# A change to a kernel

A Trainium2 kernel in raw Bass. Each change is traced through the code before it is run; then its result is given, and at the end why.

## The inputs

From the reference program:

~~~python
kernel_name = 'mk_perceiver_d2_seqx_r4_1e10bf'
~~~

The reference program's inputs, by name, type and shape:

~~~text
x: float32 [8, 64, 256]
ctx_1024: float32 [8, 1601, 256]
L0_xattn_Wq: float32 [256, 256]
L0_xattn_Wk: float32 [256, 256]
L0_xattn_Wv: float32 [256, 256]
L0_xattn_Wo: float32 [256, 256]
L0_attn_Wq: float32 [256, 256]
L0_attn_Wk: float32 [256, 256]
L0_attn_Wv: float32 [256, 256]
L0_attn_Wo: float32 [256, 256]
L0_attn_bo: float32 [256]
L0_ffn_Wg: float32 [256, 256]
L0_ffn_bg: float32 [256]
L0_ffn_We: float32 [8, 256, 256]
L0_ffn_be: float32 [8, 256]
L1_xattn_Wq: float32 [256, 256]
L1_xattn_bq: float32 [256]
L1_xattn_Wk: float32 [256, 256]
L1_xattn_bk: float32 [256]
L1_xattn_Wv: float32 [256, 256]
L1_xattn_bv: float32 [256]
L1_xattn_Wo: float32 [256, 256]
L1_xattn_bo: float32 [256]
L1_attn_A: float32 [64, 64]
L1_attn_B: float32 [64, 256]
L1_attn_C: float32 [256, 64]
L1_attn_gamma: float32 [256]
L1_attn_beta: float32 [256]
L1_ffn_router_gate: float32 [8, 256]
L1_ffn_w_gate: float32 [8, 1024, 256]
L1_ffn_router_up: float32 [8, 256]
L1_ffn_w_up: float32 [8, 1024, 256]
L1_ffn_router_down: float32 [8, 1024]
L1_ffn_w_down: float32 [8, 256, 1024]
~~~

## The kernel

This version passes the check below. Parts that the changes do not touch are left out, as marked.

~~~python
from contextlib import ExitStack
import concourse.bass as bass
import numpy as np
from concourse import mybir
F32 = mybir.dt.float32
F16 = mybir.dt.float16
U32 = mybir.dt.uint32
ALU = mybir.AluOpType
ACT = mybir.ActivationFunctionType
AX = mybir.AxisListType
P = 128
D = 256
KC = D // P
B = 8
G = 2 * B
NQ = 64
T = B * NQ
TT = T // P
H = 16
DH = D // H
NP = H // 2
S = 1601
KT = -(-S // P)
HALF = (S + 1) // 2
E = 8
FI = 1024
IT = FI // P
N = 64
BANK = 512
SIDE = 64
# ... lines 31 to 33 left out
W_SCALE = 256.0
# ... lines 35 to 40 left out
QUARTERS = [(0, HALF - HALF // 2), (HALF - HALF // 2, HALF // 2), (HALF, HALF // 2), (HALF + HALF // 2, HALF // 2)]
QW = QUARTERS[0][1]
V_TILES = [range(2 * v, min(2 * v + 2, KT)) for v in range((KT + 1) // 2)]
K_UNITS, V_UNITS = 8, len(V_TILES)
# ... lines 45 to 72 left out
SSM = {0: ["out"], 1: ["s_norm"], 2: ["s_turn"], 3: ["s_u"], 4: ["s_0"], 5: ["s_1"], 6: ["s_2"], 7: ["s_3"],
       8: ["s_4"], 9: ["s_5"], 10: ["s_y"], 11: ["g_stats"], 12: ["g_norm"], 13: ["g_clean"], 14: ["m_stats"],
       15: ["m_norm"], 16: ["m_turn"], 17: ["r_logits"], 18: ["r_pick"]}
QUERIES = ["q_stats", "q_norm", "q_turn", "q_make", "q_store"]
FIRST = {(0, 0): 1, (1, 4): 2, (1, 9): 3}
# ... lines 78 to 84 stand in the diff
    for start, t in FIRST.items():
        n = at - KT * start[0] - start[1]
        if 0 <= n < len(QUERIES):
            found.append((QUERIES[n], 0, t))
    if (g, k) in STAGE_AT:
        found.append(("stage", 0, STAGE_AT[g, k]))
    if (g, k) in POWERS_AT:
        found.append(("power", 0, POWERS_AT[g, k]))
    for t in range(TT):
# ... lines 94 to 103 stand in the diff
        return units[:at - 1] + ["S", units[at - 1]] + units[at + 1:]
    return units
def round_of(name, g):
# ... lines 107 to 135 left out
    before, last = {}, {3: ("q32_done", 1)}
# ... lines 137 to 140 left out
        before[name, r] = last.get(at)
        last[at] = read_by(name, r)
# ... lines 143 to 156 left out
    last[3] = read_by("O", G - 1)
    for event in LAST:
# ... lines 159 to 171 left out
def build(nc, d, out):
    with ExitStack() as ctx:
        def sb(stack, name, shape, dt=F32):
            return stack.enter_context(nc.sbuf_tensor(name, shape, dt))
        sems = {}
        def sem(name):
            if name not in sems:
                sems[name] = ctx.enter_context(nc.semaphore(name))
            return sems[name]
        def need(eng, name, value):
            if value > 0:
# ... lines 183 to 192 stand in the diff
        ident16 = sb(ctx, "ident16", [P, P], F16)
        small = sb(ctx, "small", [P, 24])
        bias = sb(ctx, "bias", [P, 2, 2])
        rows = sb(ctx, "rows", [P, 4, D])
        sel = sb(ctx, "sel", [P, P])
        half = sb(ctx, "half", [P, 1])
# ... lines 199 to 201 left out
        rdw = sb(ctx, "rdw", [P, IT, E])
# ... lines 203 to 208 left out
        cmb = sb(ctx, "cmb", [P, 3 * TT, E])
        cmb2 = sb(ctx, "cmb2", [P, 3 * TT, E])
        SM_IOTA, SM_MIX, SM_HEAD = 2, 10, 18
# ... lines 212 to 217 left out
        xh = sb(ctx, "xh", [P, KC, P], F16)
        xl = sb(ctx, "xl", [P, KC, P], F16)
# ... lines 220 to 233 left out
        with ExitStack() as s:
            st_s = sb(s, "st_s", [N, 2, NQ])
            g_a = sb(s, "g_a", [P, D])
            g_n = sb(s, "g_n", [P, D])
            g_m = sb(s, "g_m", [P, D])
            g_z = sb(s, "g_z", [P, D])
            g_f = sb(s, "g_f", [P, D], U32)
        with ExitStack() as s:
            stage0 = sb(s, "stage0", [P, KC * 2 * D])
            q32 = sb(s, "q32", [P, 2, P])
# ... lines 244 to 249 stand in the diff
        a_w = sb(ctx, "a_w", [P, D])
        a_wT = sb(ctx, "a_wT", [P, KC, P])
# ... lines 252 to 257 left out
        with ExitStack() as s:
            c32b = sb(s, "c32b", [P, 2, HALF])
# ... lines 260 to 294 stand in the diff
        qbcur = [sb(ctx, f"qbcur{i}", [P, 2, 2, P], F16) for i in range(2)]
        mpart = sb(ctx, "mpart", [P, NP, 4])
        m32 = sb(ctx, "m32", [P, NP])
# ... lines 298 to 300 left out
        ps = ctx.enter_context(nc.psum_tensor("ps", [P, 8, BANK], F32))
        flat = ps[:, :, :].rearrange("p b c -> p (b c)")
# ... lines 303 to 308 stand in the diff
        @block.sync
        def _(sp):
            def load(dst, src, name):
                sp.dma_start(dst, src).then_inc(sem(name), 16)
            def load_ctx(n):
                b, (k0, w), kc = n // 4, HALVES[n % 4 // 2], n % 2
                if ctx_last(n) is not None:
                    sp.wait_ge(sem("clo_done"), ctx_last(n) + 1)
# ... lines 317 to 330 left out
                sp.wait_ge(sem("klo_done"), K_UNITS * r + 4 * mt + 4)
# ... lines 332 to 337 left out
                sp.wait_ge(sem("q_out"), 48 * (TT * layer + b // 2 + 1))
# ... lines 339 to 346 left out
                sp.wait_ge(sem("q_out"), 48 * (TT * layer + b // 2 + 1))
# ... lines 348 to 357 left out
                sp.wait_ge(sem("clo_done"), 4 * b + 4)
# ... lines 359 to 364 left out
                sp.wait_ge(sem("v_mm"), V_UNITS * (r - 2) + (4 if h == 0 else V_UNITS))
# ... lines 366 to 368 left out
            def event(name, layer, t):
                if name == "q_store":
                    store_queries(layer, t)
                elif name == "a_v":
                    sp.wait_ge(sem("a_v"), t + 1)
                    for n in range(2):
                        load(d["scratch"][2 * t + n].rearrange("h s c -> s h c"),
                             a_v[NQ * n:NQ * n + NQ, :].rearrange("s (h c) -> s h c", h=H), "scratch_out")
                elif name == "a_qk":
                    sp.wait_ge(sem("scratch_out"), 32 * (t + 1))
                    load(a_w[:, :], d["scratch"].rearrange("b h (q s) c -> (b h q) (s c)", q=4)[P * t:P * t + P, :],
                         "a_w_in")
# ... lines 381 to 396 left out
            sp.wait_ge(sem("clo_done"), 8)
# ... lines 398 to 400 left out
            for g in range(G):
                for k in range(KT):
# ... lines 403 to 422 left out
                    if (g, k) == (2, 0):
                        sp.wait_ge(sem("stage_lo"), STAGE_JOBS)
                        load(aw[:, :, :, :], d["aw"], "aw_in")
                        sp.wait_ge(sem("q_mm"), TT)
                        load(wq[:, :, :], d["wq"][1], "wq1_in")
                    if (g, k) == (B, 8):
                        sp.wait_ge(sem("xo_mm"), TT)
                        load(wo[:, :, :], d["wo"][1], "wo1_in")
                    if (g, k) == (B + 3, 0):
                        sp.wait_ge(sem("f_m"), TT)
                        load(rows[:, 0:2, :], d["rows"][:, 4:6, :], "gamma_in")
# ... lines 434 to 447 stand in the diff
        @block.gpsimd
        def _(pool):
            def load(dst, src, name):
                pool.dma_start(dst, src).then_inc(sem(name), 16)
            def inverse_root(i):
                pool.wait_ge(sem("var_ready"), i + 1)
                nc.gpsimd.tensor_tensor(rstd[:, :], ve[:, :], half[:, :], ALU.pow).then_inc(sem("rstd_ready"), 1)
            def klo(r, ku):
                mt, (k0, w) = ku // 4, QUARTERS[ku % 4]
# ... lines 457 to 464 stand in the diff
                          "m_stats": "m_"}[name]
                    inverse_root(stats_index(to, 1, t))
            nc.gpsimd.memset(half[:, :], -0.5).then_inc(sem("half_ready"), 1)
# ... lines 468 to 486 left out
            for g in range(G):
                for k in range(KT):
                    for name in STEP_UNITS[k]:
                        if name[0] in "KN" and has_unit(name, g):
# ... lines 491 to 498 stand in the diff
                                        ALU.subtract).then_inc(sem("ilo_done"), 1)
        @block.tensor
        def _(pe):
            def mm(o, lhsT, rhs, start, stop, shared=False):
                return nc.tensor.matmul(o, lhsT, rhs, start=start, stop=stop, skip_group_check=shared)
            def room(*unit):
                if BEFORE[unit]:
                    pe.wait_ge(sem(BEFORE[unit][0]), BEFORE[unit][1])
            def input_ready(r, h):
                if r < B:
                    pe.wait_ge(sem("clo_done"), 4 * r + 2 * h + 2)
                else:
                    for h_ in range(h + 1):
                        pe.wait_ge(sem(f"parts_in{h_}"), 32 * (r - B + 1))
# ... lines 513 to 521 left out
                last.then_inc(sem("k_mm"), 1)
# ... lines 523 to 531 left out
                last.then_inc(sem("v_mm"), 1)
# ... lines 533 to 545 left out
                last.then_inc(sem("p_mm"), 1)
# ... lines 547 to 557 left out
            def run_unit(name, r, prologue=False):
                room(name, r)
                letter, i = name[0], int(name[1:] or 0)
                o = None if letter == "O" else slot[place(name, prologue)]
                if letter in "KN":
                    k_unit(r, i, o)
                elif letter == "V":
                    v_unit(r, i, o)
                elif letter == "P":
                    p_unit(r, i, o)
                elif letter == "T":
                    t_unit(r, o)
                else:
                    o_unit(r)
            def scores(g, k):
# ... lines 573 to 577 left out
                    pe.wait_ge(sem("row_done"), g + 1)
# ... lines 579 to 581 left out
                for j in range(NP):
                    for side in range(2):
# ... lines 584 to 586 left out
                        if j == NP - 1:
                            last.then_inc(sem("main_mm"), 1)
            def weigh(g, k):
# ... lines 590 to 592 left out
                if k % 2 == 0:
                    pe.wait_ge(sem("v_done"), V_UNITS * g + k // 2 + 1)
                pe.wait_ge(sem("exp_done"), 2 * KT * g + 2 * k + 2)
                for gr in range(GROUPS):
                    for c in range(4):
                        h = 4 * gr + c
                        at = BANK * (h % 2) + NQ * (h // 2)
                        last = mm(pvb[32 * c:32 * c + VW, gr, :], v[0:n, k, h, :], p32[0:n, buf, at:at + NQ],
                                  k == 0 and gr == 0, k == KT - 1, True)
                last.then_inc(sem("pv_mm"), 1)
            def project(o, lhsT, rhs):
# ... lines 604 to 610 stand in the diff
                xT = [xnT[:, kc, :] for kc in range(KC)]
                if name.endswith("_turn"):
# ... lines 613 to 617 left out
                elif name == "out":
                    if t == 0:
                        pe.wait_ge(sem(f"wo{layer}_in"), 16)
                    pe.wait_ge(sem("oT_done"), 2 * (B * layer + 2 * t + 2))
# ... lines 622 to 675 left out
                    last.then_inc(sem("f_mm"), 1)
# ... lines 677 to 699 left out
            for g in range(G):
                for k in range(KT):
                    for name in STEP_UNITS[k]:
# ... lines 703 to 712 left out
                        else:
                            run_unit(name, round_of(name, g))
                    for name, layer, t in events(g, k):
                        event(name, layer, t)
# ... lines 717 to 755 stand in the diff
                    router_down(it - 1)
# ... lines 757 to 763 stand in the diff
                pe.wait_ge(sem("wlo_done"), w + 1)
                if e == 0:
                    pe.wait_ge(sem("ilo_done"), IT)
                    pe.wait_ge(sem("inter"), IT)
# ... lines 768 to 778 stand in the diff
        def _(act):
            def split_stage(z):
                act.wait_ge(sem(f"stage_in{z % 2}"), 16 * (z // 2 + 1) if z < 6 else 16 * 5)
                s = stage[z % 2]
                if z < 2:
                    w = s[:, :].rearrange("p (k w c) -> p k w c", k=KC, w=2)
                    nc.scalar.activation(wkh[z][:, :, :], w[:, :, 0, :], ACT.Copy, scale=W_SCALE)
                    ins = nc.scalar.activation(wvh[z][:, :, :], w[:, :, 1, :], ACT.Copy, scale=W_SCALE)
                elif z < 6:
                    ins = nc.scalar.activation(fwh[:, (z - 2) // 2, 1024 * (z % 2):1024 * (z % 2) + 1024], s[:, :],
                                               ACT.Copy, scale=W_SCALE)
                else:
                    act.wait_ge(sem("fb_clear"), 1)
                    for r in (slice(64, 65), slice(96, 97)):
                        ins = nc.scalar.activation(fb[r, 1024 * (z % 2):1024 * (z % 2) + 1024], s[r, :], ACT.Copy,
                                                   scale=W_SCALE)
                ins.then_inc(sem("stage_hi"), 1)
            def split_ctx(n):
                g, i, s = n // 4, n % 4, ctx_slot(n)
                h, kc, u = i // 2, i % 2, g % 2
# ... lines 799 to 803 left out
            def after_unit(name, r, prologue=False):
# ... lines 805 to 808 left out
                    act.wait_ge(sem("k_mm"), K_UNITS * r + i + 1)
# ... lines 810 to 817 left out
                elif letter == "V" and layer == 0:
                    kts = V_TILES[i]
                    n = TILE_ROWS[kts[0]]
                    act.wait_ge(sem("v_mm"), V_UNITS * r + i + 1)
                    need(act, "pv_mm", KT * (r - 1) + kts[-1] + 1)
                    nc.scalar.activation(v[0:n, kts[0]:kts[-1] + 1, :, 0:DH],
                                         o[0:n, 0:D * len(kts)].rearrange("p (k h d) -> p k h d", h=H, d=DH),
                                         ACT.Copy, scale=1 / W_SCALE).then_inc(sem("v_done"), 1)
                elif letter == "T":
# ... lines 827 to 829 left out
                    for side in range(2):
                        ins = nc.scalar.activation(qcur[r % 2][SIDE * side:SIDE * side + 1, :, :],
                                                   o[0:1, :].rearrange("p (j s q) -> p s j q", j=NP, s=2)[:, side],
                                                   ACT.Copy, scale=-1.0)
                    ins.then_inc(sem("row_done"), 1)
            def exps(g, k):
                n, step = TILE_ROWS[k], KT * g + k
                need(act, "pv_mm", step - PRING + 1)
                for side in range(2):
                    act.wait_ge(sem("main_mm"), 2 * step + side + 1)
                    nc.scalar.activation(p32[0:n, step % PRING, BANK * side:BANK * side + BANK], ps[0:n, side, :],
# ... lines 841 to 854 stand in the diff
                    act.wait_ge(sem("xnT_mm"), m + 1)
                    nc.scalar.activation(xnT[:, :, :], mid[:, 0:D].rearrange("p (k c) -> p k c", k=KC), ACT.Copy)\
                       .then_inc(sem("xnT_ready"), 1)
                    if name == "f_turn":
                        act.wait_ge(sem("xnT_ready"), m + 1)
                        nc.scalar.activation(xh[:, :, :], xnT[:, :, :], ACT.Copy).then_inc(sem("xh_ready"), 1)
                elif name == "q_make":
# ... lines 862 to 864 left out
                    for mt in range(2):
                        o = mid[:, P * mt:P * mt + P]
                        if layer:
                            ins = nc.scalar.activation(q32[:, mt, :], o, ACT.Identity, bias=bias[:, 0, mt:mt + 1])
                        else:
                            ins = nc.scalar.activation(q32[:, mt, :], o, ACT.Copy)
                    ins.then_inc(sem("q32_done"), 1)
# ... lines 872 to 879 left out
                    act.wait_ge(sem("q_out"), 48 * (TT + t))
# ... lines 881 to 895 left out
                elif name[:2] == "f_" and name[2:].isdigit():
                    i = int(name[2:])
                    act.wait_ge(sem("f_w"), t + 1)
                    act.wait_ge(sem("f_mm"), 4 * t + i + 1)
                    for n in range(2):
                        q = 8 * t + 2 * i + n
                        need(act, "f_add", q - 3)
                        nc.scalar.activation(f_y[:, q % 4, :], mid[:, D * n:D * n + D], ACT.Relu,
                                             scale=f_w[:, 2 * i + n:2 * i + n + 1]).then_inc(sem("f_r"), 1)
# ... lines 905 to 911 left out
                elif name == "r_logits":
                    act.wait_ge(sem("r_top"), t + 1)
                    nc.scalar.activation(pr[:, t:2 * TT:TT, 1:2], prt[:, t:2 * TT:TT, 1:2], ACT.Exp)\
# ... lines 915 to 920 stand in the diff
            split_ctx(0)
            event("q_turn", 0, 0)
# ... lines 923 to 932 left out
            for g in range(G):
                for k in range(KT):
# ... lines 935 to 938 left out
                            after_unit(name, round_of(name, g))
                    if k in CTX_STEPS and g + 2 < B:
# ... lines 941 to 984 stand in the diff
            chained = [0]
            def link(ins):
                chained[0] += 1
                ins.then_inc(sem("dve_chain"), 1)
# ... lines 989 to 996 left out
            def split_stage(z):
                dve.wait_ge(sem("stage_hi"), z + 1)
                s = stage[z % 2]
                if z < 2:
                    w = s[:, :].rearrange("p (k w c) -> p k w c", k=KC, w=2)
                    for n, (hi, lo) in enumerate(((wkh, wkl), (wvh, wvl))):
                        ins = nc.vector.scalar_tensor_tensor(lo[z][:, :, :], w[:, :, n, :], W_SCALE, hi[z][:, :, :],
# ... lines 1004 to 1018 left out
                                        ALU.subtract).then_inc(sem("clo_done"), 1)
# ... lines 1020 to 1025 left out
                    dve.wait_ge(sem("v_mm"), V_UNITS * r + i + 1)
# ... lines 1027 to 1031 left out
                        .broadcast_to([n, len(kts), H, DH]), ALU.mult, ALU.add).then_inc(sem("v_done"), 1)
# ... lines 1033 to 1037 left out
                    dve.wait_ge(sem("p_mm"), 2 * NP * r + i + 1)
# ... lines 1039 to 1042 left out
                                         AX.X).then_inc(sem("max_done"), 1)
                elif letter == "T":
                    dve.wait_ge(sem("max_done"), 2 * NP * (r + 1))
# ... lines 1046 to 1051 left out
            def divide(r, half):
                two = slice(2 * half, 2 * half + 2)
                dve.wait_ge(sem("o_mm"), r + 1)
                need(dve, "xo_mm", r // 2)
                nc.vector.reciprocal(rinv[:, two, :], mid[:, 2 * NQ * half:2 * NQ * half + 2 * NQ]
                                     .rearrange("p (g q) -> p g q", g=2)).then_inc(sem(f"o_inverse{half}"), 1)
                dve.wait_ge(sem(f"o_inverse{half}"), r + 1)
                nc.vector.tensor_tensor(oT[:, two, NQ * (r % 2):NQ * (r % 2) + NQ], osum[:, two, :],
                                        rinv[:, two, :], ALU.mult).then_inc(sem("oT_done"), 1)
            def take_sums(r):
                dve.wait_ge(sem("pv_mm"), KT * (r + 1))
                need(dve, "oT_done", 2 * r)
# ... lines 1064 to 1071 stand in the diff
                    ins = nc.vector.max(top[:, i, :], lgm[:, i, :])
                link(ins)
                for i in range(3 * TT)[which]:
                    ins = nc.vector.max_index(topi[:, i, :], top[:, i, :], lgm[:, i, :])
# ... lines 1076 to 1079 left out
            def combine(which, n):
# ... lines 1081 to 1084 left out
                for i in range(3 * TT)[which]:
                    nc.vector.tensor_scalar(cmb[:, i, :], small[:, SM_IOTA:SM_IOTA + E], topf[:, i, 0:1],
                                            pr[:, i, 0:1], ALU.is_equal, ALU.mult)
                    ins = nc.vector.tensor_scalar(cmb2[:, i, :], small[:, SM_IOTA:SM_IOTA + E], topf[:, i, 1:2],
# ... lines 1089 to 1097 left out
            def event(name, layer, t):
                xt = x[:, t % TT, :]
                if name == "out":
                    dve.wait_ge(sem("xo_mm"), TT * layer + t + 1)
                    ins = nc.vector.tensor_tensor(xt, xt, mid[:, 0:D], ALU.add)
                    ins.then_inc(sem("x_added"), 1)
                    dve.wait_ge(sem("x_added"), TT * layer + t + 1)
                    if layer:
                        link(nc.vector.tensor_tensor(xt, xt, rows[:, 2, :], ALU.add))
                    stats(xt)
                elif name in ("a_norm", "f_norm", "q_norm", "s_norm"):
                    norm(stats_index(name, layer, t), xn[:, :], xt).then_inc(sem("xn_ready"), 1)
                elif name == "m_norm":
                    norm(stats_index(name, layer, t), xm[:, t, :], xt).then_inc(sem("xn_ready"), 1)
                elif name == "stage":
                    split_stage(t)
                elif name == "w":
                    split_w(t)
                elif name == "a_v":
                    dve.wait_ge(sem("a_v_mm"), t + 1)
                    dve.wait_ge(sem("q_out"), 48 * (TT + t))
# ... lines 1119 to 1124 left out
                elif name == "a_p":
# ... lines 1126 to 1128 left out
                    for n in range(2):
                        ins = nc.vector.tensor_tensor(
# ... lines 1131 to 1206 left out
                elif name == "r_logits":
                    dve.wait_ge(sem("r_mm"), t + 1)
                    nc.vector.tensor_copy(lgm[:, t:2 * TT:TT, :], mid[:, 0:2 * E].rearrange("p (r e) -> p r e", r=2))\
                      .then_inc(sem("lgm_in"), 1)
                    dve.wait_ge(sem("lgm_in"), t + 1)
# ... lines 1212 to 1217 stand in the diff
            split_stage(0)
            split_ctx(0)
            split_ctx(1)
# ... lines 1221 to 1228 left out
            nc.vector.tensor_copy(ident16[:, :], ident[:, :]).then_inc(sem("const_ready"), 1)
# ... lines 1230 to 1237 left out
            dve.wait_ge(sem("max_done"), 2 * NP)
            nc.vector.memset(pvb, 0.0).then_inc(sem("pv_clear"), 1)
            for g in range(G):
                for k in range(KT):
# ... lines 1242 to 1246 left out
                    if k == DIVIDE_STEP and g:
                        divide(g - 1, 1)
                    if k in CTX_STEPS and g + 2 < B:
                        split_ctx(4 * (g + 2) + CTX_STEPS[k])
# ... lines 1251 to 1310 stand in the diff
            dve.wait_ge(sem("y_added"), E)
            nc.vector.nop().then_inc(sem("x_final"), 1)
# ... lines 1313 to 1368 left out
~~~

## The check

Each version is built for the chip and then run in the instruction-level simulator with its race detector on. The run must end, and the outputs must be finite and agree with the reference within bounds. A version can fail by a data race, a semaphore race, a deadlock, NaN or inf, wrong values, a read of memory that it has not written, or a refusal by the build. The simulator fills memory that was never written with NaN and refuses most reads of bytes that still belong to an earlier tile.

## Change 1, to the kernel above

~~~diff
--- before.py
+++ after.py
@@ -78,7 +78,29 @@
 STAGE_JOBS = 8
 STAGE_AT = {(0, 2): 1, (0, 6): 2, (0, 8): 3, (0, 10): 4, (0, 12): 5, (1, 1): 6, (1, 10): 7}
 POWERS_AT = {(0, 7): 0, (0, 9): 1, (0, 11): 2, (0, 12): 3, (1, 0): 4}
-SPLIT_AT = {(G - 1, 9): 0, (G - 1, 11): 1}
+SPLIT_AT = {(G - 1, 7): 0, (G - 1, 10): 1}
+X = [(0, e, 0, 2) for e in range(E)] + [(0, e, 2, 3) for e in range(E)] + [(1, e, 0, 2) for e in range(4)] + \
+    [(0, e, 3, 4) for e in range(E)] + [(1, e, 0, 2) for e in range(4, E)] + [(1, e, 2, 4) for e in range(E)]
+X_AT = {(G - 1, k): i for i, k in enumerate((2, 3, 4, 5, 6, 8, 9, 11))}
+X_FIRST = {1: 0, 2: 8, 3: 20}
+GATES = 4
+GATE_PARTS = [(n, e, 0, 2) for n in range(GATES) for e in range(E)] + [(n, e, 2, 3) for n in range(GATES) for e in range(E)]
+LAST_GATE_PARTS = [(n, e, 3, 4) for n in range(GATES) for e in range(E)]
+TAIL = ("g O x8 g g x9 g h2 l2 g out h3 x10 g g g g s_norm s_turn l3 g s_u g s_0 x11 g s_1 x12 g s_2 x13 g s_3 x14 g "
+        "s_4 x15 g s_5 x16 s_y g g g g g_stats x17 g g g g_norm g_clean m_stats x18 g g g g m_norm m_turn g x19 r_logits "
+        "g g g g g g g r_pick").split()
+for e in range(E):
+    TAIL += ["g", "g", f"x{20 + e}"]
+TAIL += ["g"] * (len(GATE_PARTS) - TAIL.count("g"))
+for n in range(len(LAST_GATE_PARTS)):
+    TAIL.append("d")
+    if n >= 7 and n % 2 and n < 31:
+        TAIL.append(f"x{28 + (n - 7) // 2}")
+    if n % E == E - 1:
+        TAIL += [f"h{GATES + n // E}", f"l{GATES + n // E}"]
+UNITS = [(0, it) for it in range(GATES)] + [(1, it) for it in range(GATES)] + \
+        [(r, it) for it in range(GATES, IT) for r in range(2)]
+W_RING = 4
 def events(g, k):
     at = KT * g + k
     found = []
@@ -94,10 +116,12 @@
         found += [(name, int(name[0] == "q"), t) for name in MID.get(at - KT * (2 * t + 2) - MID_START, [])]
     for t in range(TT - 1):
         found += [(name, 1, t) for name in SSM.get(at - KT * (B + 2 * t + 2) - MID_START, [])]
+    if (g, k) in X_AT:
+        found.append(("x", 1, X_AT[g, k]))
     if (g, k) in SPLIT_AT:
         found.append(("w", 1, SPLIT_AT[g, k]))
     return found
-LAST = [(name, 1, TT - 1) for n in sorted(SSM) for name in SSM[n]]
+LAST = [(name, 1, TT - 1) for name in TAIL if name in [m for n in SSM for m in SSM[n]]]
 def scores_first(units):
     at = units.index("S")
     if at and units[at - 1][0] in "KNV":
@@ -183,10 +207,14 @@
                 eng.wait_ge(sem(name), value)
         x = sb(ctx, "x", [P, TT, D])
         oT = sb(ctx, "oT", [P, GROUPS, P])
-        wkh = [sb(ctx, f"wkh{i}", [P, KC, D], F16) for i in range(2)]
-        wkl = [sb(ctx, f"wkl{i}", [P, KC, D], F16) for i in range(2)]
-        wvh = [sb(ctx, f"wvh{i}", [P, KC, D], F16) for i in range(2)]
-        wvl = [sb(ctx, f"wvl{i}", [P, KC, D], F16) for i in range(2)]
+        with ExitStack() as s:
+            xg = sb(s, "xg", [P, 2, 2, D])
+        wkh, wkl, wvh, wvl = [], [], [], []
+        for i in range(2):
+            wkh.append(sb(ctx, f"wkh{i}", [P, KC, D], F16))
+            wkl.append(sb(ctx, f"wkl{i}", [P, KC, D], F16))
+            wvh.append(sb(ctx, f"wvh{i}", [P, KC, D], F16))
+            wvl.append(sb(ctx, f"wvl{i}", [P, KC, D], F16))
         wq = sb(ctx, "wq", [P, KC, D])
         wo = sb(ctx, "wo", [P, GROUPS, D])
         ident = sb(ctx, "ident", [P, P])
@@ -244,6 +272,8 @@
             qh = sb(s, "qh", [P, 2, P], F16)
             ql = sb(s, "ql", [P, 2, P], F16)
             qb = sb(s, "qb", [P, 2, 2, 2, 2, NQ], F16)
+        with ExitStack() as s:
+            xm = sb(s, "xm", [P, TT, D])
         a_q = sb(ctx, "a_q", [P, DH, H, 4])
         a_k = sb(ctx, "a_k", [P, D])
         a_v = sb(ctx, "a_v", [P, D])
@@ -260,35 +290,37 @@
         with ExitStack() as s:
             stage1 = sb(s, "stage1", [P, KC * 2 * D])
         stage = [stage0, stage1]
+        xch, xcl = [], []
+        with ExitStack() as s:
+            xch.append(sb(s, "xch0", [P, E, KC, T], F16))
+            xcl.append(sb(s, "xcl0", [P, E, KC, T], F16))
         aw = sb(ctx, "aw", [P, 4, KC, D])
         wg = sb(ctx, "wg", [P, KC, D])
-        with ExitStack() as s:
-            wh = sb(s, "wh", [P, 2, KC * E * P], F16)
-            wl = sb(s, "wl", [P, 2, KC * E * P], F16)
         fwh = sb(ctx, "fwh", [P, KC, E * D], F16)
         fwl = sb(ctx, "fwl", [P, KC, E * D], F16)
-        with ExitStack() as s:
-            xm = sb(s, "xm", [P, TT, D])
         c32a = sb(ctx, "c32a", [P, 2, HALF])
         with ExitStack() as s:
             w32 = sb(s, "w32", [P, 3, KC * E * P])
         ks = [sb(ctx, "ks0", [P, NP, S], F16)]
         with ExitStack() as s:
-            xch = [sb(s, f"xch{r}", [P, E, KC, T], F16) for r in range(2)]
-            xcl = [sb(s, f"xcl{r}", [P, E, KC, T], F16) for r in range(2)]
-            xc = sb(s, "xc", [P, 2, TT, D])
+            xch.append(sb(s, "xch1", [P, E, KC, T], F16))
+            xcl.append(sb(s, "xcl1", [P, E, KC, T], F16))
+            wh = sb(s, "wh", [P, W_RING, KC * E * P], F16)
+            wl = sb(s, "wl", [P, W_RING, KC * E * P], F16)
+        ks.append(sb(ctx, "ks1", [P, NP, S], F16))
+        ch, cl = [sb(ctx, "ch0", [P, KC, S], F16)], [sb(ctx, "cl0", [P, KC, S], F16)]
+        kh = sb(ctx, "kh", [P, 2, S], F16)
+        kl = sb(ctx, "kl", [P, 2, S], F16)
+        k32 = sb(ctx, "k32", [P, 2, QW])
+        ch.append(sb(ctx, "ch1", [P, KC, S], F16))
+        cl.append(sb(ctx, "cl1", [P, KC, S], F16))
+        with ExitStack() as s:
             ih = sb(s, "ih", [P, IT, T], F16)
             il = sb(s, "il", [P, IT, T], F16)
             i32 = sb(s, "i32", [P, 2, T])
             sg = sb(s, "sg", [P, 3, T])
             ldT = sb(s, "ldT", [E, T])
-        ks.append(sb(ctx, "ks1", [P, NP, S], F16))
         c32 = [c32a[:, 0, :], c32a[:, 1, :], c32b[:, 0, :], c32b[:, 1, :]]
-        ch = [sb(ctx, f"ch{i}", [P, KC, S], F16) for i in range(2)]
-        cl = [sb(ctx, f"cl{i}", [P, KC, S], F16) for i in range(2)]
-        kh = sb(ctx, "kh", [P, 2, S], F16)
-        kl = sb(ctx, "kl", [P, 2, S], F16)
-        k32 = sb(ctx, "k32", [P, 2, QW])
         v = sb(ctx, "v", [P, KT, H, VW])
         p32 = sb(ctx, "p32", [P, PRING, H * NQ])
         qcur = [sb(ctx, f"qcur{i}", [P, NP, NQ], F16) for i in range(2)]
@@ -303,6 +335,14 @@
         slot = [flat[:, 2048:2560], flat[:, 2560:3072], flat[:, 3072:4096], flat[:, 1024:2048]]
         mid = ps[:, 3, :]
         pvb = ps[:, 2, 0:GROUPS * NQ].rearrange("p (g q) -> p g q", g=GROUPS)
+        def weight(w):
+            return d["wgu"][2 * UNITS[w][1] + UNITS[w][0]] if w < 2 * IT else d["wd"][w - 2 * IT]
+        def token_bank(i):
+            return 6 + i % 2 if i < X_FIRST[2] else i % 2
+        def gate_bank(it):
+            return 4 + it % GATES
+        def up_bank(it):
+            return 2 + it % 2
         block = ctx.enter_context(nc.Block())
         def heads_by_dim(q):
             return q.rearrange("p (a c) -> p c a", a=H).unsqueeze(3).broadcast_to([P, DH, H, 4])
@@ -434,14 +474,10 @@
                     if (g, k) == (G - 1, 1):
                         sp.wait_ge(sem("main_mm"), 2 * KT * (G - 1))
                         for w in range(3):
-                            load(w32[:, w, :], d["wgu"][w], f"w_in{w}")
-            for w in range(3, 2 * IT):
+                            load(w32[:, w, :], weight(w), f"w_in{w}")
+            for w in range(3, 2 * IT + E):
                 sp.wait_ge(sem("wlo_done"), w - 2)
-                load(w32[:, w % 3, :], d["wgu"][w], f"w_in{w % 3}")
-            for e in range(E):
-                w = 2 * IT + e
-                sp.wait_ge(sem("wlo_done"), w - 2)
-                load(w32[:, w % 3, :], d["wd"][e], f"w_in{w % 3}")
+                load(w32[:, w % 3, :], weight(w), f"w_in{w % 3}")
             sp.wait_ge(sem("x_final"), 1)
             load(out, x[:, :, :], "out_done")
             sp.wait_ge(sem("out_done"), 16)
@@ -457,8 +493,25 @@
                 pool.wait_ge(sem("khi_done"), K_UNITS * r + ku + 1)
                 nc.gpsimd.tensor_tensor(kl[:, mt, k0:k0 + w], k32[:, ku % 2, 0:w], kh[:, mt, k0:k0 + w],
                                         ALU.subtract).then_inc(sem("klo_done"), 1)
+            def scale_tokens(i):
+                r, e, t0, t1 = X[i]
+                if i == 0:
+                    pool.wait_ge(sem("k_mm"), K_UNITS * B)
+                    pool.wait_ge(sem("v_mm"), V_UNITS * B)
+                pool.wait_ge(sem("cmb_done"), t1)
+                need(pool, "xcT_mm", i - 1)
+                for t in range(t0, t1):
+                    ins = nc.gpsimd.tensor_scalar(xg[:, i % 2, t - t0, :], xm[:, t, :], cmb[:, TT * r + t, e:e + 1], None,
+                                                  ALU.mult)
+                ins.then_inc(sem("xg_ready"), 1)
             def event(name, layer, t):
-                if name == "q_stats":
+                if name == "r_pick" and t in X_FIRST:
+                    for i in range(2):
+                        scale_tokens(X_FIRST[t] + i)
+                elif name == "x" and t + 2 < len(X) and t + 2 - X_FIRST[2] not in (0, 1) and \
+                        t + 2 - X_FIRST[3] not in (0, 1):
+                    scale_tokens(t + 2)
+                elif name == "q_stats":
                     inverse_root(t)
                 elif name in ("out", "a_x", "f_end", "g_stats", "m_stats"):
                     to = {"out": "s_" if layer else "a_", "a_x": "f_", "f_end": "q_", "g_stats": "g_",
@@ -491,8 +544,11 @@
                             klo(round_of(name, g), int(name[1]))
                     for name, layer, t in events(g, k):
                         event(name, layer, t)
-            for name, layer, t in LAST:
-                event(name, layer, t)
+            for item in TAIL:
+                if item[0] == "x":
+                    event("x", 1, int(item[1:]))
+                else:
+                    event(item, 1, TT - 1)
             for it in range(IT):
                 pool.wait_ge(sem("ihi_done"), it + 1)
                 nc.gpsimd.tensor_tensor(il[:, it, :], i32[:, it % 2, :], ih[:, it, :],
@@ -604,7 +660,37 @@
                 for kc in range(KC):
                     last = mm(o, lhsT[kc], rhs[kc], kc == 0, kc == KC - 1)
                 return last
+            def transpose_tokens(i):
+                r, e, t0, t1 = X[i]
+                if i == 0:
+                    pe.wait_ge(sem("max_done"), 2 * NP * G)
+                    pe.wait_ge(sem("row_done"), G)
+                elif i == X_FIRST[2]:
+                    pe.wait_ge(sem("exp_done"), 2 * KT * G)
+                pe.wait_ge(sem("xg_ready"), i + 1)
+                need(pe, "xcl_ready", i - 1)
+                for t in range(t1 - t0):
+                    for kc in range(KC):
+                        o = ps[:, token_bank(i), P * (2 * kc + t):P * (2 * kc + t) + P]
+                        last = nc.tensor.transpose(o, xg[:, i % 2, t, P * kc:P * kc + P], ident[:, :])
+                last.then_inc(sem("xcT_mm"), 1)
+            def gate_part(n, e, t0, t1):
+                if e == 0 and t0 == 0:
+                    pe.wait_ge(sem("wlo_done"), n + 1)
+                    if n == 0:
+                        pe.wait_ge(sem("v_done"), V_UNITS * G)
+                if n == 0:
+                    pe.wait_ge(sem("xcl_ready"), X.index((0, e, t0, t1)) + 1)
+                tokens = slice(P * t0, P * t1)
+                for kc in range(KC):
+                    c = (kc * E + e) * P
+                    for m, (a, b_) in enumerate(((wh, xch), (wh, xcl), (wl, xch))):
+                        last = mm(ps[:, gate_bank(n), tokens], a[:, n, c:c + P], b_[0][:, e, kc, tokens],
+                                  e == 0 and kc == 0 and m == 0, e == E - 1 and kc == KC - 1 and m == 2)
+                return last
             def event(name, layer, t):
+                if name == "x":
+                    transpose_tokens(t)
                 if not event_read_by(name, layer, t):
                     return
                 room(name, layer, t)
@@ -717,39 +803,37 @@
             for k in range(2):
                 for kt in WEIGH_AT[k]:
                     weigh(G - 1, kt)
-            run_unit("O", G - 1)
-            for name, layer, t in LAST:
-                event(name, layer, t)
-            def scaled_transposes(i):
-                pe.wait_ge(sem(f"xc_ready{i % 2}"), i // 2 + 1)
-                if i >= 2:
-                    pe.wait_ge(sem("xcl_ready"), i - 1)
-                for t in range(TT):
-                    for kc in range(KC):
-                        last = nc.tensor.transpose(ps[:, 4 + 2 * (i % 2) + kc, P * t:P * t + P],
-                                                   xc[:, i % 2, t, P * kc:P * kc + P], ident[:, :])
-                last.then_inc(sem("xcT_mm"), 1)
+            parts, last_parts = iter(GATE_PARTS), iter(LAST_GATE_PARTS)
+            for item in TAIL:
+                if item == "O":
+                    run_unit("O", G - 1)
+                elif item == "g":
+                    gate_part(*next(parts))
+                elif item == "d":
+                    n, e, t0, t1 = next(last_parts)
+                    last = gate_part(n, e, t0, t1)
+                    if e == E - 1:
+                        last.then_inc(sem("gu_mm"), 1)
+                elif item[0] == "x":
+                    event("x", 1, int(item[1:]))
+                else:
+                    event(item, 1, TT - 1)
             def router_down(it):
                 pe.wait_ge(sem("inter"), it + 1)
-                last = mm(ps[0:E, 4, :], rdw[:, it, :], i32[:, it % 2, :], it == 0, it == IT - 1)
+                last = mm(ps[0:E, 1, :], rdw[:, it, :], i32[:, it % 2, :], it == 0, it == IT - 1)
                 last.then_inc(sem("rd_mm"), 1)
-            scaled_transposes(0)
-            scaled_transposes(1)
-            for w in range(2 * IT):
-                it, r = w // 2, w % 2
-                bank = 2 * (it % 2) + r
-                if it >= 2:
-                    pe.wait_ge(sem("inter"), it - 1)
+            for w in range(GATES, 2 * IT):
+                r, it = UNITS[w]
+                bank = up_bank(it) if r else gate_bank(it)
+                need(pe, "inter", it - 1 if r else it - GATES + 1)
                 pe.wait_ge(sem("wlo_done"), w + 1)
                 for e in range(E):
-                    if it == 0:
-                        pe.wait_ge(sem("xcl_ready"), E * r + e + 1)
-                        if E * r + e + 2 < 2 * E:
-                            scaled_transposes(E * r + e + 2)
+                    if w == GATES:
+                        pe.wait_ge(sem("xcl_ready"), X.index((1, e, 2, 4)) + 1)
                     for kc in range(KC):
                         c = (kc * E + e) * P
                         for n, (a, b_) in enumerate(((wh, xch), (wh, xcl), (wl, xch))):
-                            last = mm(ps[:, bank, :], a[:, w % 2, c:c + P], b_[r][:, e, kc, :],
+                            last = mm(ps[:, bank, :], a[:, w % W_RING, c:c + P], b_[r][:, e, kc, :],
                                       e == 0 and kc == 0 and n == 0, e == E - 1 and kc == KC - 1 and n == 2)
                 last.then_inc(sem("gu_mm"), 1)
                 if r == 1 and it >= 1:
@@ -757,7 +841,7 @@
             router_down(IT - 1)
             pe.wait_ge(sem("ldT_ready"), 1)
             for t in range(TT):
-                last = nc.tensor.transpose(ps[:, 5, E * t:E * t + E], ldT[:, P * t:P * t + P], ident[0:E, 0:E])
+                last = nc.tensor.transpose(ps[:, 0, E * t:E * t + E], ldT[:, P * t:P * t + P], ident[0:E, 0:E])
             last.then_inc(sem("ld_mm"), 1)
             for e in range(E):
                 w = 2 * IT + e
@@ -768,11 +852,11 @@
                 if e >= 2:
                     pe.wait_ge(sem("y_added"), e - 1)
                 for t in range(TT):
-                    o = ps[:, 2 * (e % 2) + t // 2, D * (t % 2):D * (t % 2) + D]
+                    o = ps[:, 4 + 2 * (e % 2) + t // 2, D * (t % 2):D * (t % 2) + D]
                     for it in range(IT):
                         c = slice(D * it, D * it + D)
                         for n, (a, b_) in enumerate(((ih, wh), (ih, wl), (il, wh))):
-                            last = mm(o, a[:, it, P * t:P * t + P], b_[:, w % 2, c], it == 0 and n == 0,
+                            last = mm(o, a[:, it, P * t:P * t + P], b_[:, w % W_RING, c], it == 0 and n == 0,
                                       it == IT - 1 and n == 2)
                 last.then_inc(sem("d_mm"), 1)
         @block.scalar
@@ -841,14 +925,28 @@
                                          ACT.Exp, scale=DH ** -0.5).then_inc(sem("exp_done"), 1)
             def split_w(w):
                 act.wait_ge(sem(f"w_in{w % 3}"), 16 * (w // 3 + 1))
-                if w == 2 * IT or w == 2 * IT + 1:
-                    act.wait_ge(sem("gu_mm"), w - 1)
-                elif w > 2 * IT:
-                    act.wait_ge(sem("d_mm"), w - 2 * IT - 1)
-                elif w >= 2:
-                    act.wait_ge(sem("gu_mm"), w - 1)
-                nc.scalar.activation(wh[:, w % 2, :], w32[:, w % 3, :], ACT.Copy, scale=W_SCALE)\
+                if w == 0:
+                    for mt in range(2):
+                        act.wait_ge(sem(f"stacked{mt}"), 16 * 12 * G)
+                    act.wait_ge(sem("p_mm"), 2 * NP * G)
+                    act.wait_ge(sem("klo_done"), K_UNITS * G)
+                    act.wait_ge(sem("v_mm"), V_UNITS * G)
+                elif w >= W_RING:
+                    unit = w - W_RING
+                    act.wait_ge(sem("gu_mm"), min(unit + 1, 2 * IT))
+                    need(act, "d_mm", unit + 1 - 2 * IT)
+                nc.scalar.activation(wh[:, w % W_RING, :], w32[:, w % 3, :], ACT.Copy, scale=W_SCALE)\
                    .then_inc(sem("whi_done"), 1)
+            def split_tokens(i):
+                r, e, t0, t1 = X[i]
+                act.wait_ge(sem("xcT_mm"), i + 1)
+                if i == 0:
+                    act.wait_ge(sem("clo_done"), 4 * B)
+                    act.wait_ge(sem("f_mm"), 4 * TT)
+                if r == 1:
+                    act.wait_ge(sem("main_mm"), 2 * KT * G)
+                o = ps[:, token_bank(i), :].rearrange("p (k c) -> p k c", k=KC)[:, :, 0:P * (t1 - t0)]
+                nc.scalar.activation(xch[r][:, e, :, P * t0:P * t1], o, ACT.Copy).then_inc(sem("xch_ready"), 1)
             def event(name, layer, t):
                 if name.endswith("_turn"):
                     m = turn_index(name, layer, t)
@@ -915,6 +1013,8 @@
                        .then_inc(sem("r_exp"), 1)
                 elif name == "w":
                     split_w(t)
+                elif name == "x":
+                    split_tokens(t)
             act.dma_start(ident[:, :], d["ident"]).then_inc(sem("ident_in"), 16)
             act.dma_start(wq[:, :, :], d["wq"][0]).then_inc(sem("wq0_in"), 16)
             split_stage(0)
@@ -941,44 +1041,34 @@
                         split_ctx(4 * (g + 2) + CTX_STEPS[k])
                     for name, layer, t in events(g, k):
                         event(name, layer, t)
-            for name, layer, t in LAST:
-                event(name, layer, t)
+            for item in TAIL:
+                if item[0] in "xh":
+                    event("x" if item[0] == "x" else "w", 1, int(item[1:]))
+                else:
+                    event(item, 1, TT - 1)
             def inner(it):
-                act.wait_ge(sem("gu_mm"), 2 * it + 1)
+                act.wait_ge(sem("gu_mm"), UNITS.index((0, it)) + 1)
+                if it == 0:
+                    act.wait_ge(sem("pv_mm"), KT * G)
                 need(act, "inter", it)
-                nc.scalar.activation(sg[:, 0, :], ps[:, 2 * (it % 2), :], ACT.Exp, scale=-1 / W_SCALE)\
+                nc.scalar.activation(sg[:, 0, :], ps[:, gate_bank(it), :], ACT.Exp, scale=-1 / W_SCALE)\
                    .then_inc(sem("sg"), 1)
                 act.wait_ge(sem("inter"), it + 1)
                 nc.scalar.activation(ih[:, it, :], i32[:, it % 2, :], ACT.Copy).then_inc(sem("ihi_done"), 1)
-            def scale_tokens(i):
-                r, e = i // E, i % E
-                for t in range(TT):
-                    ins = nc.scalar.activation(xc[:, 1, t, :], xm[:, t, :], ACT.Copy,
-                                               scale=cmb[:, TT * r + t, e:e + 1])
-                ins.then_inc(sem("xc_ready1"), 1)
-            act.wait_ge(sem("cmb_ready"), 1)
-            scale_tokens(1)
-            for i in range(2 * E):
-                act.wait_ge(sem("xcT_mm"), i + 1)
-                b_ = 4 + 2 * (i % 2)
-                nc.scalar.activation(xch[i // E][:, i % E, :, :], ps[:, b_:b_ + 2, :], ACT.Copy)\
-                   .then_inc(sem("xch_ready"), 1)
-                if i % 2 == 1 and i + 2 < 2 * E:
-                    scale_tokens(i + 2)
-                if i == E:
-                    split_w(2)
-            for w in range(3, 2 * IT):
-                split_w(w)
-                if w % 2 == 1:
-                    inner(w // 2 - 1)
-            split_w(2 * IT)
-            inner(IT - 1)
+            for it in range(GATES):
+                inner(it)
+                split_w(2 * W_RING + it)
+            for it in range(GATES, IT):
+                split_w(2 * it + W_RING)
+                inner(it)
+                if it < IT - 1:
+                    split_w(2 * it + 1 + W_RING)
             act.wait_ge(sem("rd_mm"), IT)
-            nc.scalar.activation(ldT[:, :], ps[0:E, 4, :], ACT.Copy).then_inc(sem("ldT_ready"), 1)
-            split_w(2 * IT + 1)
+            nc.scalar.activation(ldT[:, :], ps[0:E, 1, :], ACT.Copy).then_inc(sem("ldT_ready"), 1)
+            split_w(2 * IT + W_RING - 1)
             act.wait_ge(sem("r_top"), TT + 1)
             nc.scalar.activation(pr[:, 2 * TT:3 * TT, 1:2], prt[:, 2 * TT:3 * TT, 1:2], ACT.Exp).then_inc(sem("r_exp"), 1)
-            for e in range(2, E):
+            for e in range(W_RING, E):
                 split_w(2 * IT + e)
         @block.vector
         def _(dve):
@@ -1064,8 +1154,14 @@
                 nc.vector.tensor_copy(osum[:, :, :], pvb).then_inc(sem("o_copied"), 1)
             def split_w(w):
                 dve.wait_ge(sem("whi_done"), w + 1)
-                nc.vector.scalar_tensor_tensor(wl[:, w % 2, :], w32[:, w % 3, :], W_SCALE, wh[:, w % 2, :],
+                nc.vector.scalar_tensor_tensor(wl[:, w % W_RING, :], w32[:, w % 3, :], W_SCALE, wh[:, w % W_RING, :],
                                                ALU.mult, ALU.subtract).then_inc(sem("wlo_done"), 1)
+            def split_tokens(i):
+                r, e, t0, t1 = X[i]
+                dve.wait_ge(sem("xch_ready"), i + 1)
+                o = ps[:, token_bank(i), :].rearrange("p (k c) -> p k c", k=KC)[:, :, 0:P * (t1 - t0)]
+                nc.vector.tensor_tensor(xcl[r][:, e, :, P * t0:P * t1], o, xch[r][:, e, :, P * t0:P * t1],
+                                        ALU.subtract).then_inc(sem("xcl_ready"), 1)
             def leading_two(which, n):
                 ins = None
                 for i in range(3 * TT)[which]:
@@ -1212,6 +1308,9 @@
                     leading_two(slice(t, 2 * TT, TT), t)
                 elif name == "r_pick":
                     combine(slice(t, 2 * TT, TT), t)
+                    nc.vector.nop().then_inc(sem("cmb_done"), 1)
+                elif name == "x":
+                    split_tokens(t)
             dve.wait_ge(sem("x_in"), 16)
             event("q_stats", 0, 0)
             event("q_norm", 0, 0)
@@ -1251,60 +1350,47 @@
                     for name, layer, t in events(g, k):
                         event(name, layer, t)
             take_sums(G - 1)
-            divide(G - 1, 0)
-            divide(G - 1, 1)
-            for name, layer, t in LAST:
-                event(name, layer, t)
-            def scale_tokens(i):
-                r, e = i // E, i % E
-                if i >= 2:
-                    dve.wait_ge(sem("xcT_mm"), i - 1)
-                for t in range(TT):
-                    ins = nc.vector.tensor_scalar(xc[:, i % 2, t, :], xm[:, t, :], cmb[:, TT * r + t, e:e + 1], None,
-                                                  ALU.mult)
-                ins.then_inc(sem("xc_ready0"), 1)
-            nc.vector.nop().then_inc(sem("cmb_ready"), 1)
-            scale_tokens(0)
-            for i in range(2 * E):
-                dve.wait_ge(sem("xch_ready"), i + 1)
-                b_ = 4 + 2 * (i % 2)
-                nc.vector.tensor_tensor(xcl[i // E][:, i % E, :, :], ps[:, b_:b_ + 2, :], xch[i // E][:, i % E, :, :],
-                                        ALU.subtract).then_inc(sem("xcl_ready"), 1)
-                if i % 2 == 0 and i + 2 < 2 * E:
-                    scale_tokens(i + 2)
-                if i == E:
-                    split_w(2)
+            for item in TAIL:
+                if item == "O":
+                    for half in range(2):
+                        divide(G - 1, half)
+                elif item[0] in "xl":
+                    event("x" if item[0] == "x" else "w", 1, int(item[1:]))
+                else:
+                    event(item, 1, TT - 1)
             for it in range(IT):
-                if it < IT - 1:
-                    split_w(2 * it + 3)
-                g_ps, u_ps = ps[:, 2 * (it % 2), :], ps[:, 2 * (it % 2) + 1, :]
+                if it >= GATES:
+                    split_w(2 * it + W_RING)
+                g_ps, u_ps = ps[:, gate_bank(it), :], ps[:, up_bank(it), :]
                 dve.wait_ge(sem("sg"), it + 1)
                 link(nc.vector.tensor_scalar(sg[:, 1, :], sg[:, 0, :], 1.0, None, ALU.add))
                 link(nc.vector.reciprocal(sg[:, 2, :], sg[:, 1, :]))
                 link(nc.vector.tensor_tensor(sg[:, 1, :], sg[:, 2, :], g_ps, ALU.mult))
-                dve.wait_ge(sem("gu_mm"), 2 * it + 2)
+                dve.wait_ge(sem("gu_mm"), UNITS.index((1, it)) + 1)
                 if it >= 2:
                     dve.wait_ge(sem("ilo_done"), it - 1)
                     dve.wait_ge(sem("rd_mm"), it - 1)
                 nc.vector.scalar_tensor_tensor(i32[:, it % 2, :], u_ps, 1 / (W_SCALE * W_SCALE), sg[:, 1, :],
                                                ALU.mult, ALU.mult).then_inc(sem("inter"), 1)
-                if it < IT - 1:
-                    split_w(2 * it + 4)
-            split_w(2 * IT + 1)
+                if it < GATES:
+                    split_w(2 * W_RING + it)
+                elif it < IT - 1:
+                    split_w(2 * it + 1 + W_RING)
+            split_w(2 * IT + W_RING - 1)
             dve.wait_ge(sem("ld_mm"), 1)
             link(nc.vector.tensor_copy(lgm[:, 2 * TT:3 * TT, :],
-                                       ps[:, 5, 0:E * TT].rearrange("p (t e) -> p t e", t=TT)))
+                                       ps[:, 0, 0:E * TT].rearrange("p (t e) -> p t e", t=TT)))
             leading_two(slice(2 * TT, 3 * TT), TT)
             combine(slice(2 * TT, 3 * TT), TT)
             link(nc.vector.tensor_scalar(cmb2[:, 2 * TT:3 * TT, :], cmb[:, 2 * TT:3 * TT, :], 1 / W_SCALE, None,
                                          ALU.mult))
             for e in range(E):
                 dve.wait_ge(sem("d_mm"), e + 1)
-                if e + 2 < E:
-                    split_w(2 * IT + e + 2)
+                if e + W_RING < E:
+                    split_w(2 * IT + e + W_RING)
                 need(dve, "y_added", e)
                 for t in range(TT):
-                    o = ps[:, 2 * (e % 2) + t // 2, D * (t % 2):D * (t % 2) + D]
+                    o = ps[:, 4 + 2 * (e % 2) + t // 2, D * (t % 2):D * (t % 2) + D]
                     ins = nc.vector.scalar_tensor_tensor(x[:, t, :], o, cmb2[:, 2 * TT + t, e:e + 1], x[:, t, :],
                                                          ALU.mult, ALU.add)
                 ins.then_inc(sem("y_added"), 1)
~~~

### Trace

1. The diff, in order:
- Schedule: new `X`, `TAIL`, `GATE_PARTS`, `UNITS`, `W_RING = 4`; `LAST` is now taken from `TAIL`.
- `xg` is placed under the layer-0 `wkh0..wvl0`.
- `xm` moves from under `c32a` to a new block just before `a_q`.
- `xch0/xcl0` move before `aw`; `xch1/xcl1/wh/wl` go under `ks1` and later; `ih/il/i32/sg/ldT` go under `v` and later.
- Banks become: tokens 6,7 then 0,1; gates 4..7; up 2,3; router 1; final transposes 0; down 4..7.
- Sync: one loading loop using `weight(w)`.
- Pool: `scale_tokens` replaces the DVE and ACT versions.
- PE: `transpose_tokens`, `gate_part`, new unit order.
- ACT and DVE: `split_tokens`, ring-4 `split_w`, new tails, `cmb_done`.

2. Do the counts in `TAIL` close? `X` holds 8+8+4+8+4+8 = 40 entries. `X_AT` issues x0..x7, the string x8..x19, the loop x20..x27, and the odd n from 7 to 29 give x28..x39. `GATE_PARTS` has 64 entries and `g` is padded to 64; `d` occurs 32 times. h2,h3 and then h4..h7 follow w0,w1 from `SPLIT_AT`. Every item is issued once.

3. Can the token pipeline stall? Pool issues scale 0,1 at r_pick t=1, then i+2 at each x. It skips 8,9 (done at r_pick t=2) and 20,21 (done at r_pick t=3). Entry 20 needs `cmb_done` 4, and r_pick for t=3 precedes x20 in `TAIL`. `need(pool, "xcT_mm", i - 1)` at i=2 waits for 1, so slot 0 has been read. No cycle is seen.

4. Is `xg` safe where it lies? It takes 2*2*256*4 = 4096 bytes; the four layer-0 weights are 1024 bytes each. Pool waits for `k_mm` 64 and `v_mm` 56, which are all the layer-0 K and V units. Closed by those two waits.

5. Do the PSUM banks collide? Banks 6,7 are taken after `max_done` and `row_done`. Gate 2 in bank 6 follows gate 0, whose e=7 part waits for `xcl_ready` 8. Banks 0,1 are taken after `exp_done` 2*KT*G. A later `start` for tokens 2:3 clears the bank's bits, but the 0:2 group has finished e=7 by then; the Trainium skill (PSUM) says only bits are cleared, not data, so the finished sums survive. The up banks 2,3 are written after `xcl_ready` has reached 33 or more, which lies behind the DVE reads of `mid` and `pvb` in its order.

6. Does the weight ring reuse slots in time? w=4 reuses slot 0 after `gu_mm` 1, the full finish of gate 0. w=16 waits for `gu_mm` 13. w=20 waits for `gu_mm` 16 and `d_mm` 1. PE counts `gu_mm` for gates 0..3 in order at the last `d` parts, then w=4 onward. The `inner` index `UNITS.index((0, it)) + 1` gives 1..4 and then 9, 11, 13, 15, as `UNITS` lists them.

7. Where does `xm` now lie, and who else writes there? Three blocks follow one another at one level: the `g_*` block, the `stage0` block and the new `xm` block. Each opens its own `ExitStack` and closes it, so all three begin at the same address, followed by `a_q`. The hunk's line numbers (qh at 244, `a_q` at 247) leave no hidden line between them.
Offsets per partition: `st_s` 0..512, `g_a` 512..1536, `g_n` 1536..2560, `g_m` 2560..3584, `g_z` 3584..4608. `xm` takes 0..4096, tile 0 at 0..1024, tile 1 at 1024..2048.
`stage0` and `a_q` have earlier lifetimes (stages in g 0 and 1, attention in the MID events), so those two overlays are plausible. The `g_*` block is not obviously earlier.

8. Are `st_s` and `g_*` live while `xm` is? Their names go with the `s_*`, `g_stats`, `g_norm`, `g_clean` events; the bodies are left out. Those events recur for every tile: t=0 from step KT*10+MID_START, t=1 from KT*12, t=2 from KT*14, t=3 in `TAIL`. `m_norm` of tile 0 writes `norm(stats_index(name, layer, t), xm[:, t, :], xt)` at the 15th step of its series. The series for tiles 1, 2 and 3 come later, while `scale_tokens` still needs `xm[:, 0, :]` up to x31. Before the change, `xm` had its own place under `c32a`, away from these temporaries.

9. Could some wait order these accesses? `scale_tokens(2)` is issued at (15, 2), and the next ones through k=11; each reads `xm` tiles 0 and 1, bytes 0..2048. Tile 2's state and gated-norm events run over steps 14*13+MID_START+3 to +13, and tile 3's run in `TAIL` between x11 and x18. Take x17: Pool issues scale 19, entry (1, 3, 0, 2), after its wait `xcT_mm` 18. DVE, after splitting x17, goes to `g_norm`, whose waits are on statistics and `rstd_ready` that Pool gave before x17. Nothing printed makes DVE wait for scale 19's `xg_ready` before `g_norm`; only PE waits on `xg_ready` directly. So a write to `g_a` or `g_n` and Pool's read of `xm` are unordered. Beyond ordering, tile 0 would already hold tile 1's temporaries, so values would be wrong as well.

10. Other overlays, briefly. `sg` sits over `p32` and is first written after `pv_mm` KT*G; `i32` and `ih` follow from it. `wh/wl` wait at w=0 for `stacked`, `p_mm`, `klo_done` and `v_mm`; `xch1` waits for `main_mm`. GpSimd `tensor_scalar` reads SBUF only, which is legal.

11. Weighing: counts, rings and banks hold up. The placement of `xm` over `st_s`, `g_a`, `g_n`, `g_m` and part of `g_z` does not, given that the hidden bodies use those buffers as their names say. Two faults follow: an unordered Pool read against temporaries being written, which the race detector meets while running, and wrong values, seen only at the end. The expected first failure is a data race.

Verdict before the run: it fails with a data race (chance of passing: 14 in 100).

### Result

The version read memory that it had not written, or went out of bounds.

~~~text
RuntimeError: Attempt to read data for sbuf tensor xm (id: 69) accessed memory that's potentially conflicting with
  - st_s (line 199, 
~~~

## Trying a fix

Steps 7 to 9 found it: `xm` starts where `st_s` does, the pair in the message, which is cut after "line 199,". The repair needs `xm` clear of the SSM temporaries: over the dead layer-0 K/V weights, with the later-born `xg` behind `g_f`.

~~~diff
--- before.py
+++ after.py
@@ -209,5 +209,5 @@
         oT = sb(ctx, "oT", [P, GROUPS, P])
         with ExitStack() as s:
-            xg = sb(s, "xg", [P, 2, 2, D])
+            xm = sb(s, "xm", [P, TT, D])
         wkh, wkl, wvh, wvl = [], [], [], []
         for i in range(2):
@@ -267,4 +267,5 @@
             g_z = sb(s, "g_z", [P, D])
             g_f = sb(s, "g_f", [P, D], U32)
+            xg = sb(s, "xg", [P, 2, 2, D])
         with ExitStack() as s:
             stage0 = sb(s, "stage0", [P, KC * 2 * D])
@@ -273,6 +274,4 @@
             ql = sb(s, "ql", [P, 2, P], F16)
             qb = sb(s, "qb", [P, 2, 2, 2, 2, NQ], F16)
-        with ExitStack() as s:
-            xm = sb(s, "xm", [P, TT, D])
         a_q = sb(ctx, "a_q", [P, DH, H, 4])
         a_k = sb(ctx, "a_k", [P, D])
@@ -280,4 +279,5 @@
         a_w = sb(ctx, "a_w", [P, D])
         a_wT = sb(ctx, "a_wT", [P, KC, P])
+        a_end = sb(ctx, "a_end", [P, 384])
         a_z = sb(ctx, "a_z", [P, D])
         a_mT = sb(ctx, "a_mT", [P, P])
@@ -497,6 +497,5 @@
                 r, e, t0, t1 = X[i]
                 if i == 0:
-                    pool.wait_ge(sem("k_mm"), K_UNITS * B)
-                    pool.wait_ge(sem("v_mm"), V_UNITS * B)
+                    pool.wait_ge(sem("q_out"), 48 * 2 * TT)
                 pool.wait_ge(sem("cmb_done"), t1)
                 need(pool, "xcT_mm", i - 1)
~~~

`xm` fills exactly the 4096 bytes of the four layer-0 weights, dead before its first write. `xg` spans bytes 5632 to 9728, behind the temporaries; `a_end` adds 1536 bytes so that it stays off later tensors, and the `q_out` wait covers stores from `qb`. The risks are the space total, which rests on left-out sizes, and a second overlay fault, such as `wg` under `xch0`, that this read hid. The repair is somewhat more likely to pass than not. Chance of passing: 64 in 100.

The patched version passed the check.

The run confirms the placement and that the space total holds; the version was not run on a chip. The patch cures the fault, since `xm` no longer shares bytes with the temporaries. It gives up 1536 bytes per partition for `a_end`. No run tested `a_end` or the `q_out` wait alone, so neither is proven needed. The risk named for `wg` under `xch0` did not show in this check.

## Why change 1 failed

The rule, from the check, is that most reads are refused when their bytes have since been taken by another tensor. Blocks that follow one another at one level start at the same address, so only lifetimes keep them apart. Before the change `xm` lay under `c32a`, whose layer-0 use was over, and apart from buffers that later tiles use again. By the code's addresses a chip would read overwritten tokens too, if the left-out bodies write `st_s` and the `g_*` buffers for later tiles, as their names say.

The trace in hindsight. Steps 7 and 8 found the overlay and the reuse by later tiles. Step 11 ranked it wrongly: "an unordered Pool read against temporaries being written, which the race detector meets while running, and wrong values, seen only at the end". It assumed that the race is reported before the read is refused, although step 9 had said that tile 0 "would already hold tile 1's temporaries".

That overwrite needs no race. In DVE's event order tile 1's series follows `m_norm` of tile 0, and `scale_tokens(0)` waits for `cmb_done` 2, which comes after tile 1's `r_pick`. So the refused read does not depend on the schedule, if the left-out bodies use `st_s` for each tile.

Step 7 called the `stage0` overlay "plausible", and nothing shown contradicts it: in the failing version `xm` ended at byte 4096, where `q32` begins. The patched version's wait on `q_out` belongs to the new place of `xg`, over `ql` and `qb`.

Step 9 has two slips that do not change its finding. The scalings of tiles 0 and 1 do not run "through k=11": x6 and x7 issue none, because 8 and 9 are scaled at `r_pick` t=2, so the last in that stretch is `scale_tokens(7)` at k=8. In `TAIL`, tile 3's `s_u` and `s_0` stand before x11, not after it.

To carry over. When a buffer moves into a sibling `ExitStack`, list every tensor whose bytes overlap the buffer's and see whether any of them is written, for a later tile for instance, between a write of the buffer and its last read. If the waits order such a write before that read, forecast the refused read ahead of a race.
